# A change to a kernel

A Trainium2 kernel in raw Bass. Each change is traced through the code before it is run; then its result is given, and at the end why.

## The inputs

The reference program's inputs, by name, type and shape:

~~~text
dense_ctx: float32 [1024, 16]
ids: int32 [1024, 32]
tbl_0: float32 [1250, 64]
tbl_1: float32 [12500, 64]
tbl_2: float32 [12500, 64]
tbl_3: float32 [1250, 64]
tbl_4: float32 [125000, 64]
tbl_5: float32 [1250, 64]
tbl_6: float32 [1000, 64]
tbl_7: float32 [12500, 64]
tbl_8: float32 [12500, 64]
tbl_9: float32 [1250, 64]
tbl_10: float32 [12500, 64]
tbl_11: float32 [1250, 64]
tbl_12: float32 [125000, 64]
tbl_13: float32 [125000, 64]
tbl_14: float32 [1000, 64]
tbl_15: float32 [1000, 64]
tbl_16: float32 [12500, 64]
tbl_17: float32 [1000, 64]
tbl_18: float32 [12500, 64]
tbl_19: float32 [1000, 64]
tbl_20: float32 [12500, 64]
tbl_21: float32 [1000, 64]
tbl_22: float32 [1250, 64]
tbl_23: float32 [1000, 64]
tbl_24: float32 [1250, 64]
tbl_25: float32 [1250, 64]
tbl_26: float32 [1000, 64]
tbl_27: float32 [1000, 64]
tbl_28: float32 [1250, 64]
tbl_29: float32 [1000, 64]
tbl_30: float32 [1000, 64]
tbl_31: float32 [1000, 64]
W_top1: float32 [512, 512]
b_top1: float32 [512]
W_top2: float32 [512, 256]
b_top2: float32 [256]
W_top3: float32 [256, 1]
L0_rec_kernel: float32 [64, 496, 64]
~~~

## The kernel

This version passes the check below.

~~~python
import numpy as np
import concourse.bass as bass
from concourse import mybir
from contextlib import ExitStack
BATCH, FIELDS, EMBED, DENSE = 1024, 32, 64, 16
PAIRS = FIELDS * (FIELDS - 1) // 2
HID1, HID2 = 512, 256
P = 128
BB = 256
BLOCKS = BATCH // BB
SUB = BB // P
TILES = FIELDS // 2
UNITS = [(c, t) for c in range(1, FIELDS) for t in range((c + 1) // 2)]
QUAD = 4
QUADS = len(UNITS) // QUAD
ZGROUPS = 4
SLOTS = QUADS // ZGROUPS
assert len(UNITS) == 256 and SLOTS * 2 == 32
KCHUNK = 8
KCHUNKS = len(UNITS) // KCHUNK
KHALF = KCHUNK // 2 * P
NAT, HL, MOV, PROD, KST = 4, 2, 4, 4, 4
LEAD = 6
ZLAG = 2
def z_row(n, h):
    q, tile = divmod(n, QUAD)
    group, slot = divmod(q, SLOTS)
    return group, 32 * tile + 2 * slot + h
def last_quad(t):
    return ((t + 1) ** 2 - 1) // QUAD
def prep_events():
    at = {}
    for t in range(TILES):
        q = t * t // QUAD - LEAD
        at.setdefault(q % QUADS, []).append((q < 0, t))
    return at
PREP = prep_events()
AHEAD = [t for q in sorted(PREP) for nxt, t in PREP[q] if nxt]
def runs(q):
    out = []
    for k in range(QUAD):
        c, t = UNITS[QUAD * q + k]
        if out and UNITS[QUAD * q + k - 1][0] == c:
            out[-1][1] += 1
        else:
            out.append([k, 1, t])
    return out
def tower(nc, ids, tables, kern, dense, w1, b1, w2, b2, w3, out):
    f32, f32r, u32 = mybir.dt.float32, mybir.dt.float32r, mybir.dt.uint32
    ALU, ACT = mybir.AluOpType, mybir.ActivationFunctionType
    with ExitStack() as ctx:
        def sb(name, shape, dt=f32):
            return ctx.enter_context(nc.sbuf_tensor(name, shape, dt))
        def pb(name, shape):
            return ctx.enter_context(nc.psum_tensor(name, shape, f32))
        def sem(name):
            return ctx.enter_context(nc.semaphore(name))
        z_dram = nc.dram_tensor("z_dram", (ZGROUPS, P, BATCH), f32, kind="Internal").ap()
        with nc.sbuf_tensor("k_split", [P, len(UNITS) * P], f32r) as k_split:
            pass
        with ExitStack() as over:
            def sb2(name, shape):
                return over.enter_context(nc.sbuf_tensor(name, shape, f32))
            w1_sb = sb2("w1_sb", [P, ZGROUPS, HID1])
            w2_sb = sb2("w2_sb", [P, HID1 // P, HID2])
            w3_sb = sb2("w3_sb", [P, HID2 // P])
            b1_sb = sb2("b1_sb", [P, HID1 // P])
            b2_sb = sb2("b2_sb", [P, HID2 // P])
            zT = sb2("zT", [P, ZGROUPS, BATCH])
            h1T = sb2("h1T", [P, HID1 // P, BATCH])
            h2T = sb2("h2T", [P, HID2 // P, BATCH])
            y_sb = sb2("y_sb", [1, BATCH])
        ctx.enter_context(nc.sbuf_tensor("k_split_space", [P, len(UNITS) * P], f32r))
        rows = sb("rows", [P, 2, TILES, BB])
        nat = sb("nat", [P, NAT, SUB, P])
        hl = sb("hl", [P, HL, 2, BB], f32r)
        mov = sb("mov", [P, MOV, 2, 2, BB], f32r)
        prod = sb("prod", [P, PROD, QUAD, BB])
        z_sb = sb("z_sb", [P, 2, 2, BB])
        ids_sb = sb("ids_sb", [P, BATCH // P * FIELDS], u32)
        ident = sb("ident", [P, P])
        sel = sb("sel", [P, 62])
        def k_raw(s):
            return rows[:, 1, 4 * s:4 * s + 2, :].rearrange("p a b -> p (a b)")
        def k_hi(s):
            return rows[:, 1, 4 * s + 2:4 * s + 4, :].rearrange("p a b -> p (a b)").bitcast(f32r)
        u_ps = [pb(f"u_ps{s}", [P, QUAD, BB]) for s in range(2)]
        t_ps = pb("t_ps", [P, 2 * BB])
        z_ps = [pb(f"z_ps{h}", [P, 2, BB]) for h in range(2)]
        ids_in, ident_zero, ident_ready = sem("ids_in"), sem("ident_zero"), sem("ident_ready")
        sel_zero, sel_ready = sem("sel_zero"), sem("sel_ready")
        gathered = [sem(f"gathered{s}") for s in range(NAT)]
        transposed, rows_ready, hi_ready, lo_ready = sem("transposed"), sem("rows_ready"), sem("hi_ready"), sem("lo_ready")
        mov_ready = [sem(f"mov_ready{s}") for s in range(MOV)]
        k_in = [sem(f"k_in{s}") for s in range(KST)]
        k_hi_ready, k_lo_ready = sem("k_hi_ready"), sem("k_lo_ready")
        k_ready = [sem(f"k_ready{s}") for s in range(KST)]
        u_ready, prod_ready, summed = sem("u_ready"), sem("prod_ready"), sem("summed")
        z_out = sem("z_out")
        z_saved = [sem(f"z_saved{h}") for h in range(2)]
        mlp_in, z_back, dense_in = sem("mlp_in"), sem("z_back"), sem("dense_in")
        h1_ps_ready, h1_ready = sem("h1_ps_ready"), sem("h1_ready")
        h2_ps_ready, h2_ready = sem("h2_ps_ready"), sem("h2_ready")
        y_ps_ready, y_ready, stored = sem("y_ps_ready"), sem("y_ready"), sem("stored")
        def over_blocks(eng, body):
            body(0, True, False)
            with eng.Fori(1, BLOCKS - 1) as b:
                body(b, False, False)
            body(BLOCKS - 1, False, True)
        def h_ps(n):
            return u_ps[(n // 2) % 2][:, 2 * (n % 2):2 * (n % 2) + 2, :].rearrange("p a b -> p (a b)")
        block = ctx.enter_context(nc.Block())
        @block.gpsimd
        def _(pool):
            pool.wait_ge(ids_in, 16)
            for T in range(BLOCKS * TILES):
                b, t = divmod(T, TILES)
                if T >= NAT:
                    pool.wait_ge(transposed, T - NAT + 1)
                for f in (2 * t, 2 * t + 1):
                    for s in range(SUB):
                        col = (SUB * b + s) * FIELDS + f
                        pool.indirect_dma_start(
                            nat[:, T % NAT, s, (f % 2) * EMBED:(f % 2 + 1) * EMBED], None, tables[f],
                            bass.IndirectOffsetOnAxis(ids_sb[:, col:col + 1], 0)).then_inc(gathered[T % NAT], 16)
                if T == 0:
                    nc.gpsimd.memset(ident[:], 0.0).then_inc(ident_zero, 1)
                    pool.wait_ge(ident_zero, 1)
                    nc.gpsimd.affine_select(out=ident[:], in_=ident[:], compare_op=ALU.not_equal, fill=1.0, base=0,
                                            pattern=[[-1, P]], channel_multiplier=1).then_inc(ident_ready, 1)
        @block.sync
        def _(sp):
            sp.dma_start(ids_sb[:], ids).then_inc(ids_in, 16)
            def value(v):
                if not isinstance(v, int):
                    sp.compute_val(v)
                return v
            def k_load(ch):
                if ch >= KST:
                    sp.wait_ge(k_ready[ch % KST], 64 * (ch // KST))
                sp.dma_start(k_raw(ch % KST), kern[ch]).then_inc(k_in[ch % KST], 16)
            def k_spread(ch):
                s, c0 = ch % KST, ch * KCHUNK * P
                sp.wait_ge(k_lo_ready, ch + 1)
                for half in range(2):
                    cols = slice(c0 + half * KHALF, c0 + (half + 1) * KHALF)
                    src = slice(EMBED * half, EMBED * (half + 1))
                    sp.dma_start(k_split[0:EMBED, cols].bitcast(f32), k_hi(s)[src, :].bitcast(f32)).then_inc(k_ready[s], 16)
                    sp.dma_start(k_split[EMBED:P, cols].bitcast(f32), k_raw(s)[src, :]).then_inc(k_ready[s], 16)
            def mov_spread(b, t):
                old = t - MOV
                split = value(b * TILES + t + 1)
                if old >= 0:
                    used = value(b * QUADS + last_quad(old) + 1)
                elif not (isinstance(b, int) and b == 0):
                    used = value((b - 1) * QUADS + last_quad(old + TILES) + 1)
                else:
                    used = 0
                sp.wait_ge(lo_ready, split)
                if not (isinstance(used, int) and used == 0):
                    sp.wait_ge(u_ready, used)
                for f in range(2):
                    for half in range(2):
                        sp.dma_start(mov[EMBED * half:EMBED * (half + 1), t % MOV, f].bitcast(f32),
                                     hl[EMBED * f:EMBED * (f + 1), t % HL].bitcast(f32)).then_inc(mov_ready[t % MOV], 16)
            for ch in range(KST):
                k_load(ch)
            ch_next = 0
            for t in AHEAD:
                k_spread(ch_next)
                if ch_next >= 2:
                    k_load(ch_next + 2)
                ch_next += 1
                mov_spread(0, t)
            def body(b, first, last):
                ch = ch_next
                for q in range(QUADS):
                    for nxt, t in PREP.get(q, []):
                        if not (nxt and last):
                            mov_spread(b + 1 if nxt else b, t)
                    if first and q % 2 == 0 and ch < KCHUNKS:
                        k_spread(ch)
                        if ch + 2 < KCHUNKS:
                            k_load(ch + 2)
                        ch += 1
            over_blocks(sp, body)
            sp.wait_ge(u_ready, BLOCKS * QUADS)
            sp.dma_start(w1_sb[:], w1).then_inc(mlp_in, 16)
            sp.dma_start(w2_sb[:], w2).then_inc(mlp_in, 16)
            sp.dma_start(w3_sb[:], w3).then_inc(mlp_in, 16)
            sp.dma_start(b1_sb[:], b1).then_inc(mlp_in, 16)
            sp.dma_start(b2_sb[:], b2).then_inc(mlp_in, 16)
            for h in range(2):
                sp.wait_ge(z_saved[h], 16 * BLOCKS)
            sp.dma_start(zT[:], z_dram.rearrange("g p n -> p g n")).then_inc(z_back, 16)
            sp.wait_ge(z_back, 16)
            k = 0
            for n, (c, t) in enumerate(UNITS):
                if c == 2 * t + 1:
                    g, r = z_row(n, 1)
                    sp.dma_start(zT[r:r + 1, g, :], dense[k:k + 1, :]).then_inc(dense_in, 16)
                    k += 1
            sp.wait_ge(y_ready, 2)
            sp.dma_start(out, y_sb[:]).then_inc(stored, 16)
            sp.wait_ge(stored, 16)
        @block.scalar
        def _(act):
            def k_round(ch):
                s = ch % KST
                act.wait_ge(k_in[s], 16 * (ch // KST + 1))
                nc.scalar.activation(k_hi(s), k_raw(s), ACT.Copy).then_inc(k_hi_ready, 1)
            def rows_out(b, t):
                act.wait_ge(transposed, b * TILES + t + 1)
                if not (isinstance(b, int) and b == 0):
                    if t == 0 and isinstance(b, int) and b == 1:
                        for s in range(KST):
                            act.wait_ge(k_ready[s], 64 * (KCHUNKS // KST))
                    if isinstance(b, int) and b == 1:
                        pass
                    elif t == 0:
                        act.wait_ge(prod_ready, (b - 1) * QUADS)
                nc.scalar.activation(rows[:, b % 2, t, :], t_ps[:, 0:BB], ACT.Copy).then_inc(rows_ready, 1)
                use = t - HL
                if use >= 0:
                    act.wait_ge(mov_ready[use % MOV], 64 * (b * (TILES // MOV) + use // MOV + 1))
                elif not (isinstance(b, int) and b == 0):
                    act.wait_ge(mov_ready[use % MOV], 64 * b * (TILES // MOV))
                nc.scalar.activation(hl[:, t % HL, 0, :], t_ps[:, 0:BB], ACT.Copy).then_inc(hi_ready, 1)
            def z_evacuate(b, h):
                act.wait_ge(summed, b * QUADS + (h + 1) * (QUADS // 2))
                if not (isinstance(b, int) and b == 0):
                    act.wait_ge(z_saved[h], 16 * b)
                nc.scalar.activation(z_sb[:, h], z_ps[h][:], ACT.Copy).then_inc(z_out, 1)
                act.wait_ge(z_out, 2 * b + h + 1)
                act.dma_start(z_dram[2 * h:2 * h + 2, :, bass.ds(b * BB, BB)].rearrange("g p n -> p g n"),
                              z_sb[:, h]).then_inc(z_saved[h], 16)
            for ch in range(2):
                k_round(ch)
            ch0 = 2
            for t in AHEAD:
                rows_out(0, t)
                k_round(ch0)
                ch0 += 1
            def body(b, first, last):
                ch = ch0
                for q in range(QUADS):
                    if q == ZLAG + 1 and not first:
                        z_evacuate(b - 1, 1)
                    if q == QUADS // 2 + ZLAG + 1:
                        z_evacuate(b, 0)
                    for nxt, t in PREP.get(q, []):
                        if not (nxt and last):
                            rows_out(b + 1 if nxt else b, t)
                    if first and q % 2 == 0 and ch < KCHUNKS:
                        k_round(ch)
                        ch += 1
            body(0, True, False)
            with act.Fori(1, BLOCKS - 1) as b:
                body(b, False, False)
            body(BLOCKS - 1, False, True)
            z_evacuate(BLOCKS - 1, 1)
            act.wait_ge(mlp_in, 80)
            n = 0
            for hb in range(2):
                cols = slice(hb * 512, (hb + 1) * 512)
                for m in range(HID1 // P):
                    n += 1
                    act.wait_ge(h1_ps_ready, n)
                    nc.scalar.activation(h1T[:, m, cols], h_ps(n - 1), ACT.Relu, bias=b1_sb[:, m:m + 1]).then_inc(h1_ready, 1)
            for hb in range(2):
                cols = slice(hb * 512, (hb + 1) * 512)
                for m in range(HID2 // P):
                    n += 1
                    act.wait_ge(h2_ps_ready, n - 8)
                    nc.scalar.activation(h2T[:, m, cols], h_ps(n - 1), ACT.Relu, bias=b2_sb[:, m:m + 1]).then_inc(h2_ready, 1)
            for hb in range(2):
                act.wait_ge(y_ps_ready, hb + 1)
                nc.scalar.activation(y_sb[0:1, hb * 512:(hb + 1) * 512], h_ps(n)[0:1, :], ACT.Copy).then_inc(y_ready, 1)
                n += 1
        @block.vector
        def _(dve):
            nc.vector.memset(sel[:], 0.0).then_inc(sel_zero, 1)
            dve.wait_ge(sel_zero, 1)
            nc.vector.memset(sel[0:EMBED, 30:31], 1.0).then_inc(sel_ready, 1)
            nc.vector.memset(sel[EMBED:P, 31:32], 1.0).then_inc(sel_ready, 1)
            def k_rest(ch):
                dve.wait_ge(k_hi_ready, ch + 1)
                s = ch % KST
                nc.vector.tensor_tensor(k_raw(s).bitcast(f32r), k_raw(s), k_hi(s), ALU.subtract).then_inc(k_lo_ready, 1)
            def rows_rest(b, t):
                dve.wait_ge(rows_ready, b * TILES + t + 1)
                dve.wait_ge(hi_ready, b * TILES + t + 1)
                nc.vector.tensor_tensor(hl[:, t % HL, 1, :], rows[:, b % 2, t, :], hl[:, t % HL, 0, :],
                                        ALU.subtract).then_inc(lo_ready, 1)
            for ch in range(2):
                k_rest(ch)
            ch0 = 2
            for t in AHEAD:
                rows_rest(0, t)
                k_rest(ch0)
                ch0 += 1
            def body(b, first, last):
                ch = ch0
                for q in range(QUADS):
                    for nxt, t in PREP.get(q, []):
                        if not (nxt and last):
                            rows_rest(b + 1 if nxt else b, t)
                    if first and q % 2 == 0 and ch < KCHUNKS:
                        k_rest(ch)
                        ch += 1
                    dve.wait_ge(u_ready, b * QUADS + q + 1)
                    if not first or q >= PROD:
                        dve.wait_ge(summed, b * QUADS + q - PROD + 1)
                    for k, count, t in runs(q):
                        op = nc.vector.tensor_tensor(prod[:, q % PROD, k:k + count, :], u_ps[q % 2][:, k:k + count, :],
                                                     rows[:, b % 2, t:t + count, :], ALU.mult)
                    op.then_inc(prod_ready, 1)
            over_blocks(dve, body)
        @block.tensor
        def _(pe):
            def transpose(b, t):
                pe.wait_ge(gathered[t % NAT], 64 * (b * (TILES // NAT) + t // NAT + 1))
                if not (isinstance(b, int) and b == 0 and t == 0):
                    pe.wait_ge(hi_ready, b * TILES + t)
                for s in range(SUB):
                    op = nc.tensor.transpose(t_ps[:, s * P:(s + 1) * P], nat[:, t % NAT, s, :], ident[:])
                op.then_inc(transposed, 1)
            def interact(b, q, first):
                if not first or q >= 2:
                    pe.wait_ge(prod_ready, b * QUADS + q - 1)
                if first and q % (KCHUNK // QUAD) == 0:
                    ch = q // (KCHUNK // QUAD)
                    pe.wait_ge(k_ready[ch % KST], 64 * (ch // KST + 1))
                for k in range(QUAD):
                    n = QUAD * q + k
                    c, t = UNITS[n]
                    ct = c // 2
                    if t == 0:
                        pe.wait_ge(mov_ready[ct % MOV], 64 * (b * (TILES // MOV) + ct // MOV + 1))
                    for part in range(2):
                        op = nc.tensor.matmul(u_ps[q % 2][:, k, :], k_split[:, n * P:(n + 1) * P],
                                              mov[:, ct % MOV, c % 2, part, :], start=part == 0, stop=part == 1)
                op.then_inc(u_ready, 1)
            def add_up(b, q):
                group, slot = divmod(q, SLOTS)
                pe.wait_ge(prod_ready, b * QUADS + q + 1)
                if q % (QUADS // 2) == 0 and not (isinstance(b, int) and b == 0):
                    pe.wait_ge(z_out, 2 * (b - 1) + q // (QUADS // 2) + 1)
                for k in range(QUAD):
                    op = nc.tensor.matmul(z_ps[group // 2][32 * k:32 * k + 32, group % 2, :],
                                          sel[:, 30 - 2 * slot:62 - 2 * slot], prod[:, q % PROD, k, :],
                                          start=slot == 0, stop=slot == SLOTS - 1)
                op.then_inc(summed, 1)
            pe.wait_ge(ident_ready, 1)
            pe.wait_ge(sel_ready, 2)
            for t in AHEAD:
                transpose(0, t)
            def body(b, first, last):
                for q in range(QUADS):
                    for nxt, t in PREP.get(q, []):
                        if not (nxt and last):
                            transpose(b + 1 if nxt else b, t)
                    interact(b, q, first)
                    if q >= ZLAG:
                        add_up(b, q - ZLAG)
                    elif not first:
                        add_up(b - 1, q - ZLAG + QUADS)
            over_blocks(pe, body)
            for q in range(QUADS - ZLAG, QUADS):
                add_up(BLOCKS - 1, q)
            pe.wait_ge(prod_ready, BLOCKS * QUADS)
            pe.wait_ge(mlp_in, 80)
            pe.wait_ge(z_back, 16)
            pe.wait_ge(dense_in, 16 * DENSE)
            n = 0
            for hb in range(2):
                cols = slice(hb * 512, (hb + 1) * 512)
                for m in range(HID1 // P):
                    if n >= 4:
                        pe.wait_ge(h1_ready, n - 3)
                    for g in range(ZGROUPS):
                        op = nc.tensor.matmul(h_ps(n), w1_sb[:, g, m * P:(m + 1) * P], zT[:, g, cols],
                                              start=g == 0, stop=g == ZGROUPS - 1)
                    op.then_inc(h1_ps_ready, 1)
                    n += 1
            for hb in range(2):
                cols = slice(hb * 512, (hb + 1) * 512)
                pe.wait_ge(h1_ready, 4 * (hb + 1))
                for m in range(HID2 // P):
                    pe.wait_ge(h1_ready, n - 3)
                    for g in range(HID1 // P):
                        op = nc.tensor.matmul(h_ps(n), w2_sb[:, g, m * P:(m + 1) * P], h1T[:, g, cols],
                                              start=g == 0, stop=g == HID1 // P - 1)
                    op.then_inc(h2_ps_ready, 1)
                    n += 1
            for hb in range(2):
                cols = slice(hb * 512, (hb + 1) * 512)
                pe.wait_ge(h2_ready, 2 * (hb + 1))
                for g in range(HID2 // P):
                    op = nc.tensor.matmul(h_ps(n)[0:1, :], w3_sb[:, g:g + 1], h2T[:, g, cols],
                                          start=g == 0, stop=g == HID2 // P - 1)
                op.then_inc(y_ps_ready, 1)
                n += 1
def kernel(**inputs):
    import concourse.bacc as bacc
    from concourse.bass_utils import run_bass_kernel_spmd
    nc = bacc.Bacc("TRN2", target_bir_lowering=False, num_devices=1)
    arrays = {}
    def dram(name, a):
        a = np.ascontiguousarray(a)
        arrays[name] = a
        return nc.dram_tensor(name, a.shape, mybir.dt.from_np(a.dtype), kind="ExternalInput").ap()
    k_in = np.asarray(inputs["L0_rec_kernel"])
    w1_in = np.asarray(inputs["W_top1"])
    first = [r * (2 * FIELDS - r - 1) // 2 - r - 1 for r in range(FIELDS)]
    k_units = np.zeros((EMBED, len(UNITS), 2, EMBED), k_in.dtype)
    w1_rows = np.zeros((ZGROUPS, P, HID1), w1_in.dtype)
    spare = 0
    for n, (c, t) in enumerate(UNITS):
        for h in range(2):
            r = 2 * t + h
            if r < c:
                k_units[:, n, h] = k_in[:, first[r] + c]
                w1_rows[z_row(n, h)] = w1_in[first[r] + c]
            else:
                w1_rows[z_row(n, h)] = w1_in[PAIRS + spare]
                spare += 1
    kern = k_units.reshape(EMBED, KCHUNKS, 2, KHALF).transpose(1, 2, 0, 3).reshape(KCHUNKS, P, KHALF)
    ids = np.asarray(inputs["ids"]).reshape(BATCH // P, P, FIELDS).transpose(1, 0, 2).reshape(P, -1).view(np.uint32)
    args = [dram("ids", ids), [dram(f"tbl_{f}", np.asarray(inputs[f"tbl_{f}"])) for f in range(FIELDS)],
            dram("kern", kern), dram("dense", np.asarray(inputs["dense_ctx"]).T),
            dram("w1", w1_rows.transpose(1, 0, 2)), dram("b1", np.asarray(inputs["b_top1"]).reshape(-1, P).T),
            dram("w2", np.asarray(inputs["W_top2"]).reshape(-1, P, HID2).transpose(1, 0, 2)),
            dram("b2", np.asarray(inputs["b_top2"]).reshape(-1, P).T),
            dram("w3", np.asarray(inputs["W_top3"]).reshape(-1, P).T)]
    out = nc.dram_tensor("out", (1, BATCH), mybir.dt.float32, kind="ExternalOutput").ap()
    tower(nc, *args, out)
    r = run_bass_kernel_spmd(nc, [arrays], core_ids=[0])
    return r.results[0]["out"].reshape(BATCH, 1)
~~~

## The check

Each version is built for the chip and then run in the instruction-level simulator with its race detector on. The run must end, and the outputs must be finite and agree with the reference within bounds. A version can fail by a data race, a semaphore race, a deadlock, NaN or inf, wrong values, a read of memory that it has not written, or a refusal by the build. The simulator fills memory that was never written with NaN and refuses most reads of bytes that still belong to an earlier tile.

## Change 1, to the kernel above

~~~diff
--- before.py
+++ after.py
@@ -18,9 +18,10 @@
 assert len(UNITS) == 256 and SLOTS * 2 == 32
 KCHUNK = 8
 KCHUNKS = len(UNITS) // KCHUNK
-KHALF = KCHUNK // 2 * P
-NAT, HL, MOV, PROD, KST = 4, 2, 4, 4, 4
-LEAD = 6
+KCOLS = KCHUNK * P
+KAHEAD = 5
+NAT, HL, MOV, PROD, KST = 4, 4, 4, 4, 4
+LEAD = 7
 ZLAG = 2
 def z_row(n, h):
     q, tile = divmod(n, QUAD)
@@ -28,14 +29,26 @@
     return group, 32 * tile + 2 * slot + h
 def last_quad(t):
     return ((t + 1) ** 2 - 1) // QUAD
-def prep_events():
-    at = {}
-    for t in range(TILES):
-        q = t * t // QUAD - LEAD
-        at.setdefault(q % QUADS, []).append((q < 0, t))
-    return at
-PREP = prep_events()
-AHEAD = [t for q in sorted(PREP) for nxt, t in PREP[q] if nxt]
+def first_quad(t):
+    return t * t // QUAD if t else -1
+SPLIT_AT = [first_quad(t) - LEAD for t in range(TILES)]
+REST_AT = [q + 1 for q in SPLIT_AT]
+SPREAD_AT = [max(SPLIT_AT[t] + 2, last_quad((t - MOV) % TILES) - (QUADS if t < MOV else 0) + 1) for t in range(TILES)]
+assert all(SPREAD_AT[t] <= first_quad(t) for t in range(1, TILES)) and SPREAD_AT == sorted(SPREAD_AT)
+assert all(SPREAD_AT[(t - HL) % TILES] - (QUADS if t < HL else 0) < SPLIT_AT[t] for t in range(TILES))
+def events(at):
+    out = {}
+    for t, q in enumerate(at):
+        out.setdefault(q % QUADS, []).append((q < 0, t))
+    return out
+SPLIT, REST, SPREAD = events(SPLIT_AT), events(REST_AT), events(SPREAD_AT)
+AHEAD = range(min(SPLIT_AT), 0)
+SPARE_ROWS = [z_row(n, 1) for n, (c, t) in enumerate(UNITS) if c == 2 * t + 1]
+assert len(SPARE_ROWS) == DENSE
+W1_SPLIT = {28: 0, 31: 1, 34: 2, 37: 3}
+W2_SPLIT = {40: 0}
+Z_SPLIT = {45: 0, 48: 1, 51: 2, 54: 3}
+Z_LAST_SPLIT = {58: 0, 60: 1}
 def runs(q):
     out = []
     for k in range(QUAD):
@@ -58,48 +71,56 @@
         z_dram = nc.dram_tensor("z_dram", (ZGROUPS, P, BATCH), f32, kind="Internal").ap()
         with nc.sbuf_tensor("k_split", [P, len(UNITS) * P], f32r) as k_split:
             pass
-        with ExitStack() as over:
-            def sb2(name, shape):
-                return over.enter_context(nc.sbuf_tensor(name, shape, f32))
-            w1_sb = sb2("w1_sb", [P, ZGROUPS, HID1])
-            w2_sb = sb2("w2_sb", [P, HID1 // P, HID2])
-            w3_sb = sb2("w3_sb", [P, HID2 // P])
-            b1_sb = sb2("b1_sb", [P, HID1 // P])
-            b2_sb = sb2("b2_sb", [P, HID2 // P])
-            zT = sb2("zT", [P, ZGROUPS, BATCH])
-            h1T = sb2("h1T", [P, HID1 // P, BATCH])
-            h2T = sb2("h2T", [P, HID2 // P, BATCH])
-            y_sb = sb2("y_sb", [1, BATCH])
+        over, over_bytes = ExitStack(), [0]
+        with over:
+            def sb2(name, shape, dt=f32):
+                over_bytes[0] += 4 * int(np.prod(shape[1:]))
+                return (over.enter_context(nc.sbuf_tensor(name, shape, dt)),
+                        min(QUADS, -(-over_bytes[0] // (4 * P * QUAD))))
+            w1_sb, _ = sb2("w1_sb", [P, ZGROUPS, HID1])
+            w2_sb, _ = sb2("w2_sb", [P, HID1 // P, HID2])
+            zT, mlp_raw_quads = sb2("zT", [P, ZGROUPS, BATCH])
+            w1_hl, _ = sb2("w1_hl", [P, 2, ZGROUPS, HID1], f32r)
+            w2_hl, w_quads = sb2("w2_hl", [P, 2, HID1 // P, HID2], f32r)
+            z_hl, z_quads = sb2("z_hl", [P, 2, ZGROUPS, BATCH], f32r)
+            h1_hl, _ = sb2("h1_hl", [P, 2, HID1 // P, BATCH], f32r)
+            h2T, _ = sb2("h2T", [P, HID2 // P, BATCH])
+            y_sb, _ = sb2("y_sb", [1, BATCH])
+        assert over_bytes[0] <= 4 * P * len(UNITS)
         ctx.enter_context(nc.sbuf_tensor("k_split_space", [P, len(UNITS) * P], f32r))
         rows = sb("rows", [P, 2, TILES, BB])
         nat = sb("nat", [P, NAT, SUB, P])
         hl = sb("hl", [P, HL, 2, BB], f32r)
         mov = sb("mov", [P, MOV, 2, 2, BB], f32r)
         prod = sb("prod", [P, PROD, QUAD, BB])
-        z_sb = sb("z_sb", [P, 2, 2, BB])
+        z_sb = sb("z_sb", [P, 2, BB])
         ids_sb = sb("ids_sb", [P, BATCH // P * FIELDS], u32)
         ident = sb("ident", [P, P])
         sel = sb("sel", [P, 62])
+        w3_sb = sb("w3_sb", [P, HID2 // P])
+        b1_sb = sb("b1_sb", [P, HID1 // P])
+        b2_sb = sb("b2_sb", [P, HID2 // P])
         def k_raw(s):
-            return rows[:, 1, 4 * s:4 * s + 2, :].rearrange("p a b -> p (a b)")
-        def k_hi(s):
-            return rows[:, 1, 4 * s + 2:4 * s + 4, :].rearrange("p a b -> p (a b)").bitcast(f32r)
+            return rows[:, 1, 4 * s:4 * s + 4, :].rearrange("p a b -> p (a b)")
+        def h1_raw(n):
+            return w1_sb[:, n % 4, :]
         u_ps = [pb(f"u_ps{s}", [P, QUAD, BB]) for s in range(2)]
-        t_ps = pb("t_ps", [P, 2 * BB])
+        t_ps = pb("t_ps", [P, BB])
         z_ps = [pb(f"z_ps{h}", [P, 2, BB]) for h in range(2)]
         ids_in, ident_zero, ident_ready = sem("ids_in"), sem("ident_zero"), sem("ident_ready")
         sel_zero, sel_ready = sem("sel_zero"), sem("sel_ready")
         gathered = [sem(f"gathered{s}") for s in range(NAT)]
-        transposed, rows_ready, hi_ready, lo_ready = sem("transposed"), sem("rows_ready"), sem("hi_ready"), sem("lo_ready")
-        mov_ready = [sem(f"mov_ready{s}") for s in range(MOV)]
+        transposed, rows_ready, lo_ready, mov_ready = sem("transposed"), sem("rows_ready"), sem("lo_ready"), sem("mov_ready")
         k_in = [sem(f"k_in{s}") for s in range(KST)]
-        k_hi_ready, k_lo_ready = sem("k_hi_ready"), sem("k_lo_ready")
-        k_ready = [sem(f"k_ready{s}") for s in range(KST)]
+        k_hi_ready, k_ready = sem("k_hi_ready"), sem("k_ready")
         u_ready, prod_ready, summed = sem("u_ready"), sem("prod_ready"), sem("summed")
         z_out = sem("z_out")
-        z_saved = [sem(f"z_saved{h}") for h in range(2)]
-        mlp_in, z_back, dense_in = sem("mlp_in"), sem("z_back"), sem("dense_in")
-        h1_ps_ready, h1_ready = sem("h1_ps_ready"), sem("h1_ready")
+        z_saved = sem("z_saved")
+        small_in, w_in, z_back = sem("small_in"), sem("w_in"), sem("z_back")
+        z_last_out = sem("z_last_out")
+        dense_in = [sem(f"dense_in{n}") for n in range(3)]
+        w_hi_ready, w_ready, zs_hi_ready, z_ready = sem("w_hi_ready"), sem("w_ready"), sem("zs_hi_ready"), sem("z_ready")
+        h1_ps_ready, h1_relu, h1_hi_ready, h1_ready = sem("h1_ps_ready"), sem("h1_relu"), sem("h1_hi_ready"), sem("h1_ready")
         h2_ps_ready, h2_ready = sem("h2_ps_ready"), sem("h2_ready")
         y_ps_ready, y_ready, stored = sem("y_ps_ready"), sem("y_ready"), sem("stored")
         def over_blocks(eng, body):
@@ -131,148 +152,142 @@
         @block.sync
         def _(sp):
             sp.dma_start(ids_sb[:], ids).then_inc(ids_in, 16)
-            def value(v):
-                if not isinstance(v, int):
-                    sp.compute_val(v)
-                return v
-            def k_load(ch):
+            for ch in range(KCHUNKS):
                 if ch >= KST:
-                    sp.wait_ge(k_ready[ch % KST], 64 * (ch // KST))
-                sp.dma_start(k_raw(ch % KST), kern[ch]).then_inc(k_in[ch % KST], 16)
-            def k_spread(ch):
-                s, c0 = ch % KST, ch * KCHUNK * P
-                sp.wait_ge(k_lo_ready, ch + 1)
+                    sp.wait_ge(k_ready, ch - KST + 1)
                 for half in range(2):
-                    cols = slice(c0 + half * KHALF, c0 + (half + 1) * KHALF)
-                    src = slice(EMBED * half, EMBED * (half + 1))
-                    sp.dma_start(k_split[0:EMBED, cols].bitcast(f32), k_hi(s)[src, :].bitcast(f32)).then_inc(k_ready[s], 16)
-                    sp.dma_start(k_split[EMBED:P, cols].bitcast(f32), k_raw(s)[src, :]).then_inc(k_ready[s], 16)
-            def mov_spread(b, t):
-                old = t - MOV
-                split = value(b * TILES + t + 1)
-                if old >= 0:
-                    used = value(b * QUADS + last_quad(old) + 1)
-                elif not (isinstance(b, int) and b == 0):
-                    used = value((b - 1) * QUADS + last_quad(old + TILES) + 1)
-                else:
-                    used = 0
-                sp.wait_ge(lo_ready, split)
-                if not (isinstance(used, int) and used == 0):
-                    sp.wait_ge(u_ready, used)
-                for f in range(2):
-                    for half in range(2):
-                        sp.dma_start(mov[EMBED * half:EMBED * (half + 1), t % MOV, f].bitcast(f32),
-                                     hl[EMBED * f:EMBED * (f + 1), t % HL].bitcast(f32)).then_inc(mov_ready[t % MOV], 16)
-            for ch in range(KST):
-                k_load(ch)
-            ch_next = 0
-            for t in AHEAD:
-                k_spread(ch_next)
-                if ch_next >= 2:
-                    k_load(ch_next + 2)
-                ch_next += 1
-                mov_spread(0, t)
-            def body(b, first, last):
-                ch = ch_next
-                for q in range(QUADS):
-                    for nxt, t in PREP.get(q, []):
-                        if not (nxt and last):
-                            mov_spread(b + 1 if nxt else b, t)
-                    if first and q % 2 == 0 and ch < KCHUNKS:
-                        k_spread(ch)
-                        if ch + 2 < KCHUNKS:
-                            k_load(ch + 2)
-                        ch += 1
-            over_blocks(sp, body)
-            sp.wait_ge(u_ready, BLOCKS * QUADS)
-            sp.dma_start(w1_sb[:], w1).then_inc(mlp_in, 16)
-            sp.dma_start(w2_sb[:], w2).then_inc(mlp_in, 16)
-            sp.dma_start(w3_sb[:], w3).then_inc(mlp_in, 16)
-            sp.dma_start(b1_sb[:], b1).then_inc(mlp_in, 16)
-            sp.dma_start(b2_sb[:], b2).then_inc(mlp_in, 16)
+                    sp.dma_start(k_raw(ch % KST)[EMBED * half:EMBED * (half + 1), :], kern[ch]).then_inc(k_in[ch % KST], 16)
+            sp.dma_start(w3_sb[:], w3).then_inc(small_in, 16)
+            sp.dma_start(b1_sb[:], b1).then_inc(small_in, 16)
+            sp.dma_start(b2_sb[:], b2).then_inc(small_in, 16)
+            done = (BLOCKS - 1) * BB
+            sp.wait_ge(u_ready, (BLOCKS - 1) * QUADS + mlp_raw_quads)
+            sp.dma_start(w1_sb[:], w1).then_inc(w_in, 16)
+            sp.dma_start(w2_sb[:], w2).then_inc(w_in, 16)
+            sp.wait_ge(z_saved, 32 * (BLOCKS - 1))
+            sp.dma_start(zT[:, :, 0:done], z_dram[:, :, 0:done].rearrange("g p n -> p g n")).then_inc(z_back, 16)
+            def dense_rows(groups, cols, landed):
+                for k, (g, r) in enumerate(SPARE_ROWS):
+                    if g in groups:
+                        sp.dma_start(zT[r:r + 1, g, cols], dense[k:k + 1, cols]).then_inc(landed, 16)
+            sp.wait_ge(z_back, 16)
+            dense_rows((0, 1, 2, 3), slice(0, done), dense_in[0])
             for h in range(2):
-                sp.wait_ge(z_saved[h], 16 * BLOCKS)
-            sp.dma_start(zT[:], z_dram.rearrange("g p n -> p g n")).then_inc(z_back, 16)
-            sp.wait_ge(z_back, 16)
-            k = 0
-            for n, (c, t) in enumerate(UNITS):
-                if c == 2 * t + 1:
-                    g, r = z_row(n, 1)
-                    sp.dma_start(zT[r:r + 1, g, :], dense[k:k + 1, :]).then_inc(dense_in, 16)
-                    k += 1
+                sp.wait_ge(z_last_out, h + 1)
+                dense_rows((2 * h, 2 * h + 1), slice(done, BATCH), dense_in[1 + h])
             sp.wait_ge(y_ready, 2)
             sp.dma_start(out, y_sb[:]).then_inc(stored, 16)
             sp.wait_ge(stored, 16)
         @block.scalar
         def _(act):
             def k_round(ch):
-                s = ch % KST
-                act.wait_ge(k_in[s], 16 * (ch // KST + 1))
-                nc.scalar.activation(k_hi(s), k_raw(s), ACT.Copy).then_inc(k_hi_ready, 1)
-            def rows_out(b, t):
+                act.wait_ge(k_in[ch % KST], 32 * (ch // KST + 1))
+                nc.scalar.activation(k_split[:, ch * KCOLS:(ch + 1) * KCOLS], k_raw(ch % KST), ACT.Copy).then_inc(k_hi_ready, 1)
+            def split_tile(b, t):
+                first, second = isinstance(b, int) and b == 0, isinstance(b, int) and b == 1
                 act.wait_ge(transposed, b * TILES + t + 1)
-                if not (isinstance(b, int) and b == 0):
-                    if t == 0 and isinstance(b, int) and b == 1:
-                        for s in range(KST):
-                            act.wait_ge(k_ready[s], 64 * (KCHUNKS // KST))
-                    if isinstance(b, int) and b == 1:
-                        pass
-                    elif t == 0:
-                        act.wait_ge(prod_ready, (b - 1) * QUADS)
-                nc.scalar.activation(rows[:, b % 2, t, :], t_ps[:, 0:BB], ACT.Copy).then_inc(rows_ready, 1)
-                use = t - HL
-                if use >= 0:
-                    act.wait_ge(mov_ready[use % MOV], 64 * (b * (TILES // MOV) + use // MOV + 1))
+                nc.scalar.activation(hl[:, t % HL, 0, :], t_ps[:], ACT.Copy)
+                if t == 0 and second:
+                    act.wait_ge(k_ready, KCHUNKS)
+                elif t == 0 and not first:
+                    act.wait_ge(prod_ready, (b - 1) * QUADS)
+                nc.scalar.activation(rows[:, b % 2, t, :], t_ps[:], ACT.Copy).then_inc(rows_ready, 1)
+            def spread_tile(b, t):
+                act.wait_ge(lo_ready, b * TILES + t + 1)
+                if t >= MOV:
+                    act.wait_ge(u_ready, b * QUADS + last_quad(t - MOV) + 1)
                 elif not (isinstance(b, int) and b == 0):
-                    act.wait_ge(mov_ready[use % MOV], 64 * b * (TILES // MOV))
-                nc.scalar.activation(hl[:, t % HL, 0, :], t_ps[:, 0:BB], ACT.Copy).then_inc(hi_ready, 1)
+                    act.wait_ge(u_ready, (b - 1) * QUADS + last_quad(t - MOV + TILES) + 1)
+                for f in range(2):
+                    for half in range(2):
+                        op = nc.scalar.activation(mov[EMBED * half:EMBED * (half + 1), t % MOV, f],
+                                                  hl[EMBED * f:EMBED * (f + 1), t % HL], ACT.Copy)
+                op.then_inc(mov_ready, 1)
             def z_evacuate(b, h):
                 act.wait_ge(summed, b * QUADS + (h + 1) * (QUADS // 2))
-                if not (isinstance(b, int) and b == 0):
-                    act.wait_ge(z_saved[h], 16 * b)
-                nc.scalar.activation(z_sb[:, h], z_ps[h][:], ACT.Copy).then_inc(z_out, 1)
+                if not (isinstance(b, int) and b == 0 and h == 0):
+                    act.wait_ge(z_saved, 32 * b + 16 * h)
+                nc.scalar.activation(z_sb[:], z_ps[h][:], ACT.Copy).then_inc(z_out, 1)
                 act.wait_ge(z_out, 2 * b + h + 1)
                 act.dma_start(z_dram[2 * h:2 * h + 2, :, bass.ds(b * BB, BB)].rearrange("g p n -> p g n"),
-                              z_sb[:, h]).then_inc(z_saved[h], 16)
-            for ch in range(2):
+                              z_sb[:]).then_inc(z_saved, 16)
+            def z_evacuate_last(h):
+                act.wait_ge(summed, (BLOCKS - 1) * QUADS + (h + 1) * (QUADS // 2))
+                nc.scalar.activation(zT[:, 2 * h:2 * h + 2, (BLOCKS - 1) * BB:], z_ps[h][:], ACT.Copy).then_inc(z_last_out, 1)
+            def mlp_round(q):
+                if q in W1_SPLIT:
+                    g = W1_SPLIT[q]
+                    if g == 0:
+                        act.wait_ge(w_in, 32)
+                        act.wait_ge(u_ready, (BLOCKS - 1) * QUADS + w_quads)
+                    nc.scalar.activation(w1_hl[:, 0, g, :], w1_sb[:, g, :], ACT.Copy).then_inc(w_hi_ready, 1)
+                if q in W2_SPLIT:
+                    nc.scalar.activation(w2_hl[:, 0], w2_sb[:], ACT.Copy).then_inc(w_hi_ready, 1)
+                if q in Z_SPLIT:
+                    g = Z_SPLIT[q]
+                    if g == 0:
+                        act.wait_ge(dense_in[0], 16 * DENSE)
+                        act.wait_ge(u_ready, (BLOCKS - 1) * QUADS + z_quads)
+                    done = (BLOCKS - 1) * BB
+                    nc.scalar.activation(z_hl[:, 0, g, 0:done], zT[:, g, 0:done], ACT.Copy).then_inc(zs_hi_ready, 1)
+                if q in Z_LAST_SPLIT:
+                    z_last_round(Z_LAST_SPLIT[q])
+            def z_last_round(g):
+                h = g // 2
+                act.wait_ge(dense_in[1 + h], 16 * sum(sg // 2 == h for sg, _ in SPARE_ROWS))
+                done = (BLOCKS - 1) * BB
+                nc.scalar.activation(z_hl[:, 0, g, done:], zT[:, g, done:], ACT.Copy).then_inc(zs_hi_ready, 1)
+            for ch in range(KAHEAD):
                 k_round(ch)
-            ch0 = 2
-            for t in AHEAD:
-                rows_out(0, t)
-                k_round(ch0)
-                ch0 += 1
+            for q in AHEAD:
+                for _, t in SPLIT.get(q % QUADS, []):
+                    split_tile(0, t)
+                for _, t in SPREAD.get(q % QUADS, []):
+                    spread_tile(0, t)
             def body(b, first, last):
-                ch = ch0
+                ch = KAHEAD
                 for q in range(QUADS):
                     if q == ZLAG + 1 and not first:
                         z_evacuate(b - 1, 1)
                     if q == QUADS // 2 + ZLAG + 1:
-                        z_evacuate(b, 0)
-                    for nxt, t in PREP.get(q, []):
+                        if last:
+                            z_evacuate_last(0)
+                        else:
+                            z_evacuate(b, 0)
+                    for nxt, t in SPLIT.get(q, []):
                         if not (nxt and last):
-                            rows_out(b + 1 if nxt else b, t)
+                            split_tile(b + 1 if nxt else b, t)
+                    for nxt, t in SPREAD.get(q, []):
+                        if not (nxt and last):
+                            spread_tile(b + 1 if nxt else b, t)
                     if first and q % 2 == 0 and ch < KCHUNKS:
                         k_round(ch)
                         ch += 1
-            body(0, True, False)
-            with act.Fori(1, BLOCKS - 1) as b:
-                body(b, False, False)
-            body(BLOCKS - 1, False, True)
-            z_evacuate(BLOCKS - 1, 1)
-            act.wait_ge(mlp_in, 80)
-            n = 0
-            for hb in range(2):
-                cols = slice(hb * 512, (hb + 1) * 512)
-                for m in range(HID1 // P):
-                    n += 1
-                    act.wait_ge(h1_ps_ready, n)
-                    nc.scalar.activation(h1T[:, m, cols], h_ps(n - 1), ACT.Relu, bias=b1_sb[:, m:m + 1]).then_inc(h1_ready, 1)
+                    if last:
+                        mlp_round(q)
+            over_blocks(act, body)
+            z_evacuate_last(1)
+            act.wait_ge(small_in, 48)
+            def h1_out(n):
+                m, cols = n % (HID1 // P), slice(n // (HID1 // P) * 512, (n // (HID1 // P) + 1) * 512)
+                act.wait_ge(h1_ps_ready, n + 1)
+                if n >= 4:
+                    act.wait_ge(h1_ready, n - 3)
+                nc.scalar.activation(h1_raw(n), h_ps(n), ACT.Relu, bias=b1_sb[:, m:m + 1]).then_inc(h1_relu, 1)
+                act.wait_ge(h1_relu, n + 1)
+                nc.scalar.activation(h1_hl[:, 0, m, cols], h1_raw(n), ACT.Copy).then_inc(h1_hi_ready, 1)
+            h1_out(0)
+            for g in (2, 3):
+                z_last_round(g)
+            for n in range(1, 8):
+                h1_out(n)
+            n = 8
             for hb in range(2):
                 cols = slice(hb * 512, (hb + 1) * 512)
                 for m in range(HID2 // P):
+                    act.wait_ge(h2_ps_ready, n - 7)
+                    nc.scalar.activation(h2T[:, m, cols], h_ps(n), ACT.Relu, bias=b2_sb[:, m:m + 1]).then_inc(h2_ready, 1)
                     n += 1
-                    act.wait_ge(h2_ps_ready, n - 8)
-                    nc.scalar.activation(h2T[:, m, cols], h_ps(n - 1), ACT.Relu, bias=b2_sb[:, m:m + 1]).then_inc(h2_ready, 1)
             for hb in range(2):
                 act.wait_ge(y_ps_ready, hb + 1)
                 nc.scalar.activation(y_sb[0:1, hb * 512:(hb + 1) * 512], h_ps(n)[0:1, :], ACT.Copy).then_inc(y_ready, 1)
@@ -285,29 +300,48 @@
             nc.vector.memset(sel[EMBED:P, 31:32], 1.0).then_inc(sel_ready, 1)
             def k_rest(ch):
                 dve.wait_ge(k_hi_ready, ch + 1)
-                s = ch % KST
-                nc.vector.tensor_tensor(k_raw(s).bitcast(f32r), k_raw(s), k_hi(s), ALU.subtract).then_inc(k_lo_ready, 1)
-            def rows_rest(b, t):
+                upper = k_split[EMBED:P, ch * KCOLS:(ch + 1) * KCOLS]
+                nc.vector.tensor_tensor(upper, k_raw(ch % KST)[EMBED:P, :], upper, ALU.subtract).then_inc(k_ready, 1)
+            def tile_rest(b, t):
                 dve.wait_ge(rows_ready, b * TILES + t + 1)
-                dve.wait_ge(hi_ready, b * TILES + t + 1)
                 nc.vector.tensor_tensor(hl[:, t % HL, 1, :], rows[:, b % 2, t, :], hl[:, t % HL, 0, :],
                                         ALU.subtract).then_inc(lo_ready, 1)
-            for ch in range(2):
+            def mlp_rest(q):
+                if q in W1_SPLIT:
+                    g = W1_SPLIT[q]
+                    dve.wait_ge(w_hi_ready, g + 1)
+                    nc.vector.tensor_tensor(w1_hl[:, 1, g, :], w1_sb[:, g, :], w1_hl[:, 0, g, :], ALU.subtract).then_inc(w_ready, 1)
+                if q in W2_SPLIT:
+                    dve.wait_ge(w_hi_ready, ZGROUPS + 1)
+                    nc.vector.tensor_tensor(w2_hl[:, 1], w2_sb[:], w2_hl[:, 0], ALU.subtract).then_inc(w_ready, 1)
+                if q in Z_SPLIT:
+                    g, done = Z_SPLIT[q], (BLOCKS - 1) * BB
+                    dve.wait_ge(zs_hi_ready, g + 1)
+                    nc.vector.tensor_tensor(z_hl[:, 1, g, 0:done], zT[:, g, 0:done], z_hl[:, 0, g, 0:done],
+                                            ALU.subtract).then_inc(z_ready, 1)
+                if q in Z_LAST_SPLIT:
+                    z_last_rest(Z_LAST_SPLIT[q])
+            def z_last_rest(g):
+                done = (BLOCKS - 1) * BB
+                dve.wait_ge(zs_hi_ready, ZGROUPS + g + 1)
+                nc.vector.tensor_tensor(z_hl[:, 1, g, done:], zT[:, g, done:], z_hl[:, 0, g, done:],
+                                        ALU.subtract).then_inc(z_ready, 1)
+            for ch in range(KAHEAD):
                 k_rest(ch)
-            ch0 = 2
-            for t in AHEAD:
-                rows_rest(0, t)
-                k_rest(ch0)
-                ch0 += 1
+            for q in AHEAD:
+                for _, t in REST.get(q % QUADS, []):
+                    tile_rest(0, t)
             def body(b, first, last):
-                ch = ch0
+                ch = KAHEAD
                 for q in range(QUADS):
-                    for nxt, t in PREP.get(q, []):
+                    for nxt, t in REST.get(q, []):
                         if not (nxt and last):
-                            rows_rest(b + 1 if nxt else b, t)
+                            tile_rest(b + 1 if nxt else b, t)
                     if first and q % 2 == 0 and ch < KCHUNKS:
                         k_rest(ch)
                         ch += 1
+                    if last:
+                        mlp_rest(q)
                     dve.wait_ge(u_ready, b * QUADS + q + 1)
                     if not first or q >= PROD:
                         dve.wait_ge(summed, b * QUADS + q - PROD + 1)
@@ -316,12 +350,21 @@
                                                      rows[:, b % 2, t:t + count, :], ALU.mult)
                     op.then_inc(prod_ready, 1)
             over_blocks(dve, body)
+            def h1_rest(n):
+                m, cols = n % (HID1 // P), slice(n // (HID1 // P) * 512, (n // (HID1 // P) + 1) * 512)
+                dve.wait_ge(h1_hi_ready, n + 1)
+                nc.vector.tensor_tensor(h1_hl[:, 1, m, cols], h1_raw(n), h1_hl[:, 0, m, cols], ALU.subtract).then_inc(h1_ready, 1)
+            h1_rest(0)
+            for g in (2, 3):
+                z_last_rest(g)
+            for n in range(1, 8):
+                h1_rest(n)
         @block.tensor
         def _(pe):
             def transpose(b, t):
                 pe.wait_ge(gathered[t % NAT], 64 * (b * (TILES // NAT) + t // NAT + 1))
                 if not (isinstance(b, int) and b == 0 and t == 0):
-                    pe.wait_ge(hi_ready, b * TILES + t)
+                    pe.wait_ge(rows_ready, b * TILES + t)
                 for s in range(SUB):
                     op = nc.tensor.transpose(t_ps[:, s * P:(s + 1) * P], nat[:, t % NAT, s, :], ident[:])
                 op.then_inc(transposed, 1)
@@ -330,13 +373,13 @@
                     pe.wait_ge(prod_ready, b * QUADS + q - 1)
                 if first and q % (KCHUNK // QUAD) == 0:
                     ch = q // (KCHUNK // QUAD)
-                    pe.wait_ge(k_ready[ch % KST], 64 * (ch // KST + 1))
+                    pe.wait_ge(k_ready, ch + 1)
                 for k in range(QUAD):
                     n = QUAD * q + k
                     c, t = UNITS[n]
                     ct = c // 2
                     if t == 0:
-                        pe.wait_ge(mov_ready[ct % MOV], 64 * (b * (TILES // MOV) + ct // MOV + 1))
+                        pe.wait_ge(mov_ready, b * TILES + ct + 1)
                     for part in range(2):
                         op = nc.tensor.matmul(u_ps[q % 2][:, k, :], k_split[:, n * P:(n + 1) * P],
                                               mov[:, ct % MOV, c % 2, part, :], start=part == 0, stop=part == 1)
@@ -353,11 +396,12 @@
                 op.then_inc(summed, 1)
             pe.wait_ge(ident_ready, 1)
             pe.wait_ge(sel_ready, 2)
-            for t in AHEAD:
-                transpose(0, t)
+            for q in AHEAD:
+                for _, t in SPLIT.get(q % QUADS, []):
+                    transpose(0, t)
             def body(b, first, last):
                 for q in range(QUADS):
-                    for nxt, t in PREP.get(q, []):
+                    for nxt, t in SPLIT.get(q, []):
                         if not (nxt and last):
                             transpose(b + 1 if nxt else b, t)
                     interact(b, q, first)
@@ -368,30 +412,29 @@
             over_blocks(pe, body)
             for q in range(QUADS - ZLAG, QUADS):
                 add_up(BLOCKS - 1, q)
-            pe.wait_ge(prod_ready, BLOCKS * QUADS)
-            pe.wait_ge(mlp_in, 80)
-            pe.wait_ge(z_back, 16)
-            pe.wait_ge(dense_in, 16 * DENSE)
+            def split_product(acc, weights, moving, parts, m, cols):
+                for g in range(parts):
+                    for x, y in ((0, 0), (1, 0), (0, 1)):
+                        op = nc.tensor.matmul(acc, weights[:, x, g, m * P:(m + 1) * P], moving[:, y, g, cols],
+                                              start=(g, x, y) == (0, 0, 0), stop=(g, x, y) == (parts - 1, 0, 1))
+                return op
+            pe.wait_ge(w_ready, ZGROUPS + 1)
             n = 0
             for hb in range(2):
-                cols = slice(hb * 512, (hb + 1) * 512)
+                pe.wait_ge(z_ready, (1 + hb) * ZGROUPS)
+                if hb == 0:
+                    pe.wait_ge(prod_ready, BLOCKS * QUADS)
                 for m in range(HID1 // P):
                     if n >= 4:
-                        pe.wait_ge(h1_ready, n - 3)
-                    for g in range(ZGROUPS):
-                        op = nc.tensor.matmul(h_ps(n), w1_sb[:, g, m * P:(m + 1) * P], zT[:, g, cols],
-                                              start=g == 0, stop=g == ZGROUPS - 1)
-                    op.then_inc(h1_ps_ready, 1)
+                        pe.wait_ge(h1_relu, n - 3)
+                    split_product(h_ps(n), w1_hl, z_hl, ZGROUPS, m, slice(hb * 512, (hb + 1) * 512)).then_inc(h1_ps_ready, 1)
                     n += 1
             for hb in range(2):
-                cols = slice(hb * 512, (hb + 1) * 512)
                 pe.wait_ge(h1_ready, 4 * (hb + 1))
                 for m in range(HID2 // P):
-                    pe.wait_ge(h1_ready, n - 3)
-                    for g in range(HID1 // P):
-                        op = nc.tensor.matmul(h_ps(n), w2_sb[:, g, m * P:(m + 1) * P], h1T[:, g, cols],
-                                              start=g == 0, stop=g == HID1 // P - 1)
-                    op.then_inc(h2_ps_ready, 1)
+                    if n < 12:
+                        pe.wait_ge(h1_relu, min(8, n - 3))
+                    split_product(h_ps(n), w2_hl, h1_hl, HID1 // P, m, slice(hb * 512, (hb + 1) * 512)).then_inc(h2_ps_ready, 1)
                     n += 1
             for hb in range(2):
                 cols = slice(hb * 512, (hb + 1) * 512)
@@ -425,7 +468,7 @@
             else:
                 w1_rows[z_row(n, h)] = w1_in[PAIRS + spare]
                 spare += 1
-    kern = k_units.reshape(EMBED, KCHUNKS, 2, KHALF).transpose(1, 2, 0, 3).reshape(KCHUNKS, P, KHALF)
+    kern = k_units.reshape(EMBED, KCHUNKS, KCOLS).transpose(1, 0, 2)
     ids = np.asarray(inputs["ids"]).reshape(BATCH // P, P, FIELDS).transpose(1, 0, 2).reshape(P, -1).view(np.uint32)
     args = [dram("ids", ids), [dram(f"tbl_{f}", np.asarray(inputs[f"tbl_{f}"])) for f in range(FIELDS)],
             dram("kern", kern), dram("dense", np.asarray(inputs["dense_ctx"]).T),
~~~

### Trace

1. The diff in order.
- Constants: `KCOLS`=1024, `KAHEAD`=5, HL 2→4, LEAD 7.
- Schedules: SPLIT, REST and SPREAD replace PREP. The MLP split tables are new.
- Overlay: adds `w1_hl`, `w2_hl`, `z_hl`, `h1_hl`. w3, b1 and b2 move outside. `z_sb` halves.
- `k_raw` covers four row tiles. `t_ps` shrinks to [P,256].
- Semaphores are merged: `k_ready`, `mov_ready`, `z_saved`.
- SP: loads kernels, then weights and z. Spreads move to ACT.
- ACT: `split_tile`, `spread_tile`, MLP rounding, last z straight into `zT`.
- DVE: residues. PE: new waits and `split_product`. Host: new `kern` layout.

2. Schedule.
- SPLIT_AT = -8,-7,-6,-5,-3,-1,2,5,9,13,18,23,29,35,42,49.
- `last_quad` = 0,0,2,3,6,8,12,15,20,24,30,35,42,48,56,63.
- SPREAD_AT = -6,-5,-4,0,1,1,4,7,11,15,20,25,31,37,44,51. It is sorted, and each entry from t=1 is at or before its first quad.
- For the second assert, t=4 compares -6 < -3 and t=5 compares -5 < -1. For t=3, 51-64=-13 < -5. Both asserts hold.
- The residues 56..63 hold only negative entries, so AHEAD visits tiles 0..5 for split, 0..4 for rest and 0..2 for spread. REST of tile 5 is at q=0 of its own block, not marked next.

3. Kernel chunks. Does the new layout give the same `k_split`?
- `kern` [32,64,1024] is loaded to both partition halves. ACT rounds all 128 partitions into `k_split`, and DVE replaces the upper half with `k_raw - upper`. The result is hi below and lo above, as before.
- Two DMAs add 32 per chunk, and ACT waits `32 * (ch // KST + 1)`. The next load of that slot waits `k_ready, ch - KST + 1`, so no two fills share the count.
- That DVE increment follows `k_hi_ready`, so both readers of the slot are finished.
- Chunk 31 is rounded at q=52. `split_tile(1,0)` at q=56 waits `k_ready, KCHUNKS` before it writes `rows[:,1]`, which holds the raw slots.

4. `hl` and `mov`. The first activation of `split_tile` has no increment. Is DVE's read of hi ordered?
- DVE waits `rows_ready`, raised by the next ACT instruction. The Trainium skill page on TensorE calls ACT strict FIFO.
- `spread_tile` waits `lo_ready`, which follows that wait, so ACT's own read of hi is covered too.
- Slot reuse: spread(t-4) precedes split(t-1) on ACT, PE waits that split's `rows_ready` before the transpose of tile t, and split(t) waits `transposed`. DVE's lo write of tile t waits `rows_ready` of t, after that spread.
- `mov` slot t%4 is overwritten only after `u_ready` covers `last_quad(t - MOV) + 1`: at t=4 of block 0 that is 1, at t=3 of block 1 it is 64. PE waits `mov_ready, b * TILES + ct + 1`.
- Partition moves are 64-lane starts at 0 and 64. Shapes are [64,2,256] on both sides.

5. Can the streams deadlock?
- ACT at q=1 needs u of quad 0, which needs `mov` tiles 0 and 1, already spread ahead. Quad 2 needs tile 3, spread at q=0, whose wait is for the whole prior block.
- DVE at q=2 waits chunk 6 from ACT, which follows split 6, which waits PE's transpose at the top of q=2. PE gets there after quad 1, needing no later DVE work.
- z: ACT at q=35 waits summed 32, produced by PE at q=33. At q=3 it waits the prior 64, produced at q=1. PE at q=34 waits a `z_out` that was raised at q=3. No cycle.

6. `z_sb` with one slot: the writer waits `z_saved, 32 * b + 16 * h`, exactly all earlier saves (0, 16, 32, …, 80). SP waits 96 before reading columns 0:768 of `z_dram`.

7. Overlay bytes.
- w1 8192, w2 12288, zT 28672 (quad 14), w1_hl 45056, w2_hl 53248 (quad 26), z_hl 86016 (quad 42), h1_hl 118784, h2T 126976, y 131072. `k_split` is 131072, so the assert passes exactly.
- SP waits 192+14. ACT waits +26 at q=28 and +42 at q=45. `z_evacuate_last(0)` waits summed 224, later than quad 14. h1_hl and h2T are written after `h1_ps_ready`, past every interaction.

8. Total SBUF: 131072+32768+4096+8192+16384+16384+2048+1024+512+248+32 = 212760, against about 208 KiB. The margin is small, some tens of bytes. Padding sel and the three small tensors to 32 bytes gives 212832, still inside.

9. MLP ordering.
- Dense: 16 DMAs on `dense_in[0]`, waited as 256. The last columns wait `z_last_out`, then `dense_in[1+h]` with the per-half count. Spare rows exist in both halves.
- `z_ready` 4 covers columns 0:768, enough for hb=0 (0:512). 8 covers hb=1. ACT and DVE both do h1 item 0, then z groups 2 and 3, while PE has already been free to issue items 0..3. No cycle.
- `h1_raw(n)` overwrites `w1_sb` after `h1_ps_ready`, which follows PE's wait for `w_ready` 5. Reuse at n=4 waits `h1_ready` 1.
- `h_ps(8)` waits `h1_relu` 5, the reader of `h_ps(4)`. `h_ps(12)` waits `h2_ready` 2. `w3_sb` is covered through ACT's `small_in, 48`.
- Both operands of `split_product` are f32r written by ACT Copy or DVE subtract. The three terms are hi·hi, lo·hi and hi·lo, with one start and one stop.

10. `t_ps`: does it now share a bank?
- `u_ps` takes 8 KiB. `t_ps` takes 8192..9216 if packed by bytes, and `z_ps0` would then begin at 9216 in the same bank. Transposes at q=2,5,9,13 would clear that bank's bits while group 0 accumulates, and ACT's `t_ps` reads would meet PE's z writes. The Trainium skill's PSUM page makes both of these faults.
- If each PSUM tensor starts on a bank, five tensors take 2+2+1+1+1 = 7 banks and nothing meets.
- The printed lines do not show the placement. The old [P, 512] shape with only `0:BB` used may be padding or a leftover. This stays open.
- Reuse of `t_ps` itself is closed: PE waits `rows_ready` of the previous tile, raised after both ACT reads.

11. Weighing. Every traced count, slot and overlay boundary closes. The remaining exposures are the PSUM placement in step 10, which would appear first as a bank conflict, and the small SBUF margin. The riskiest new access is ACT's spread into `mov`, closed by `act.wait_ge(u_ready, b * QUADS + last_quad(t - MOV) + 1)`. The forecast is a pass, with the bank question as the main doubt.

Verdict before the run: it passes the check (chance of passing: 69 in 100).

### Result

The version passed the check.

## Why change 1 passed

A near version deadlocked:

~~~text
DeadlockException: Deadlock detected!
simulate(): machine quiescent with 47 timeline(s) still parked — deadlock:
  core 0 I-1238: parked on SemWait { wait: SyncWait { sync_type: semaphore, id: 118, ant_name: Some("k_ready"), wait_mode: sem_ge_imm, wait_value: Some(32), wait_reg: None }, receive_overhead_ns: 8 }
  core 0 I-2111: parked on SemWait { wait: SyncWait { sync_type: semaphore, id: 117, ant_name: Some("k_hi_ready"), wait_mode: sem_ge_imm, wait_value: Some(32), wait_reg: None }, receive_overhead_ns: 7 }
[cut]
~~~

From that version to this one:

~~~diff
--- before.py
+++ after.py
@@ -20,5 +20,5 @@
 KCHUNKS = len(UNITS) // KCHUNK
 KCOLS = KCHUNK * P
-KAHEAD = 3
+KAHEAD = 5
 NAT, HL, MOV, PROD, KST = 4, 4, 4, 4, 4
 LEAD = 7
~~~

The place most easily broken is the handover of `rows[:, 1]` on ACT. The slots of `k_raw` lie in it, so `split_tile(1, 0)` must wait `act.wait_ge(k_ready, KCHUNKS)`, which is 32.

SPLIT_AT[0] is -8, so ACT meets that wait at q=56 of block 0. Within one q the split loop stands before `k_round(ch)`. The body rounds chunk `KAHEAD + q/2` at each even q.

With `KAHEAD = 5`, chunk 31 is rounded at q=52, ahead of the wait. DVE's `k_rest(31)` can then raise `k_ready` to 32, and the raw slots are free when ACT writes `rows`.

With `KAHEAD = 3`, chunk 31 falls at q=56, behind the wait in ACT's own stream. I-1238, parked on `k_ready` 32, is likely that ACT wait. I-2111, parked on `k_hi_ready` 32, is likely DVE in `k_rest(31)`, since `k_hi_ready, ch + 1` is 32 for chunk 31. ACT waits for DVE, and DVE waits for an activation that ACT has not reached.

The rule comes from the code: an engine stream cannot pass its own wait, so the increments that meet it must not depend on later instructions of that stream. The message confirms both values. Nothing was run on a chip.

The trace in hindsight. One detail of step 10 is false, without effect on the forecast: at q=2 PE transposes before `add_up(0)` starts group 0, so only the transposes at q=5, 9 and 13 would fall while that group accumulates. Step 3 decided it: chunk 31 at q=52, the wait for `k_ready` 32 at q=56. It recounts correctly, though the trace gave it two sentences, did not say how small the margin is, and ranked the spread into `mov` as riskiest instead.

Step 10 rested on PSUM placement that the printed lines leave out. The run reported neither a bank conflict nor wrong values, so that doubt is settled for the simulator only. The small margin of step 8 is settled too: the build accepted the sizes. Step 4's use of ACT's FIFO order to cover the hi copy, which has no increment, was accepted by the race detector; on a chip it is not run.

To carry over. When a change sets how many staging chunks are handled ahead and the staging bytes are later reused, compute the loop trip of the last chunk and check that it comes before the reuse wait in the same engine's stream, including the order inside one trip.
